# A change to a kernel

A Trainium2 kernel in raw Bass. Each change is traced through the code before it is run; then its result is given, and at the end why.

## The inputs

The reference program's inputs, by name, type and shape:

~~~text
x: float32 [8, 256, 1024]
condB_codebook: float32 [8]
itok_B_2_6: int32 [8]
L0_cond_weight: float32 [1024, 1024]
L0_cond_scale_log: float32 [1024, 8, 1]
L0_cond_lora_A: float32 [64, 1024]
L0_cond_lora_B: float32 [1024, 64]
L1_cond_W_gate: float32 [2752, 1024]
L1_cond_W_up: float32 [2752, 1024]
L1_cond_W_down: float32 [1024, 2752]
L1_cond_A_gate: float32 [1, 16, 16, 1024]
L1_cond_B_gate: float32 [1, 16, 2752, 16]
L1_cond_A_up: float32 [1, 16, 16, 1024]
L1_cond_B_up: float32 [1, 16, 2752, 16]
L1_cond_A_down: float32 [1, 16, 16, 2752]
L1_cond_B_down: float32 [1, 16, 1024, 16]
~~~

## The kernel

This version passes the check below. Parts that the changes do not touch are left out, as marked.

~~~python
import concourse.bass as bass
from concourse import mybir
from contextlib import ExitStack
import numpy as np
def cond_resid_kernel(
    nc: bass.Bass,
    x: bass.AP,
    codebook: bass.AP,
    adapter: bass.AP,
    weight: bass.AP,
    scale_log: bass.AP,
    lora_A: bass.AP,
# ... lines 13 to 23 left out
):
# ... lines 25 to 30 left out
    P = 128
    NB, SEQ, D = x.shape
    TOK = NB * SEQ
    KD = D // P
    CH = 512
    NC = TOK // CH
# ... lines 37 to 39 left out
    NJ = -(-F1 // P)
    FH = F1 - (NJ - 1) * P
    NR = A_gate.shape[1]
    R = A_gate.shape[2]
    BR = NB * R
    CB = CH // SEQ
    CR = CB * R
    RL = lora_A.shape[0]
    LEVELS = codebook.shape[0]
    NT = LEVELS - 1
    GR = scale_log.shape[1]
    HALF = CH
    SCALE0 = 32.0 / 64.0
    SCALE1 = 0.5
    Q = 32
    NI = P // Q
    DI = D // NI
# ... lines 57 to 75 left out
    def sem(name, stack):
        return stack.enter_context(nc.semaphore(name))
    with ctx:
        def keep(name, shape, dt):
            return ctx.enter_context(nc.sbuf_tensor(name, shape, dt))
        half_of = keep("half_of", [P, CB], f32)
# ... lines 82 to 84 left out
        st = ctx
        XBYTES = 7 * KD // 2 * CH * 4
# ... lines 87 to 95 left out
        qsum = place("qsum", [P, D], f32, S0 + 16384)
        eff = place("eff", [P, D], f32, S0 + 20480)
        lw = place("lw", [P, D], f32, S0 + 24576)
        la = place("la", [P, D], f32r, S0 + 28672)
# ... lines 100 to 108 left out
        lb = place("lb", [P, 2, RL], f32, S0 + 78336)
        minus = place("minus", [P, P], f32r, S0 + 78848)
        lbT = place("lbT", [P, 2, P], f32r, S0 + 79360)
        scale = place("scale", [P, KD, GR], f32, S0 + 80384)
        rscale = place("rscale", [P, KD, GR], f32, S0 + 80640)
        cb = place("cb", [P, LEVELS], f32, S0 + 80896)
# ... lines 115 to 124 left out
        bankA = pb2("bankA")
        bank7 = pb("bank7")
        bank5 = pb("bank5")
        bankC = pb2("bankC")
# ... lines 129 to 143 left out
        s_cb = sem("s_cb", st)
        s_la = sem("s_la", st)
        s_ophi = sem("s_ophi", st)
        s_lalo = sem("s_lalo", st)
        s_lb0 = sem("s_lb0", st)
# ... lines 149 to 171 left out
        s_main = sem("s_main", st)
# ... lines 173 to 184 left out
        TURN = {oc: i for i, oc in enumerate(ORDER)}
        LAST0, LAST1 = TURN[KD - 1, 0], TURN[KD - 1, 1]
# ... lines 187 to 190 left out
        NIT = NC // 2 * NJ
# ... lines 192 to 196 left out
        def wait(eng, s, n):
            if n > 0:
                eng.wait_ge(s, n)
        def rows_of(j):
            return P if j < NJ - 1 else FH
        def jof(it):
# ... lines 203 to 212 stand in the diff
        XORD = R11, T2, R21, T3, T1, T4, R22 = (0, 4, 2, 3, 1, 5, 6)
        xl_at, xh_at, ev_at = base, base + XBYTES, base + 2 * XBYTES
# ... lines 215 to 218 left out
        ev = place("ev", [P, 2, 4, CH], f32, 2 * XBYTES)
# ... lines 220 to 230 left out
        bs = place("bs", [P, 2, 2, 2 * P], f32r, S0 + 44032)
# ... lines 232 to 237 left out
        s2a = place("s2a", [P, CH], f32, S0 + 69120)
        ts = place("ts", [P, 2, 2, CH], f32r, S0 + 71168)
# ... lines 240 to 246 stand in the diff
        B11, B12, B21, B22 = range(4)
        dt_ = aux("dt", [P, 4, CH], f32, 2)
        araw = aux("araw", [P, 4, DI], f32, 2)
        atr = aux("atr", [P, 4, DI], f32, 4)
        OUT = (bank1[:, :], bankA[:, 1, :], bankA[:, 0, :], bank7[:, :], bank5[:, :], bankC[:, 1, :], bankC[:, 0, :])
        PORD = (M7, M5, M6, M1, M2, M4, M3)
# ... lines 253 to 273 left out
        ADAPT = {M2: (0, 0), M3: (0, 1), M7: (1, 1), M4: (1, None)}
# ... lines 275 to 332 left out
        s_ev = sem("p1_ev", st)
# ... lines 334 to 340 left out
        s_z = sem("p1_z", st)
# ... lines 342 to 348 left out
        s_bs = [sem(f"p1_bs{i}", st) for i in range(2)]
        s_an = sem("p1_an", st)
# ... lines 351 to 357 stand in the diff
        s_mk = sem("p1_mk", st)
        s_fl = sem("p1_fl", st)
        s_lad = sem("p1_lad", st)
        s_xtl = sem("p1_xtl", st)
        s_xsum = sem("p1_xsum", st)
# ... lines 363 to 367 left out
        s_raw = [sem(f"p1_raw{i}", st) for i in range(3)]
        s_dst = [sem(f"p1_dst{i}", st) for i in range(4)]
# ... lines 370 to 384 left out
        with nc.Block() as block:
            @block.sync
            def _(sp):
# ... lines 388 to 417 left out
                def store_wa():
# ... lines 419 to 421 left out
                    for m in range(2):
                        for n in range(4):
                            half, kh = ((0, 0), (1, 0), (1, 1), (0, 1))[n]
# ... lines 425 to 437 left out
                def load_an(it):
                    h, j = it // NJ, jof(it)
                    wait(sp, s_ar, it)
                    for half in range(2):
                        for i in range(NI):
                            i_ = min(i, rows_of(j) // Q - 1)
                            sp.dma_start(an[i * Q:(i + 1) * Q, half, :, :],
                                         Ad_d[2 * h * CR:2 * (h + 1) * CR, f_at(half, j) + i_ * Q:f_at(half, j) + (i_ + 1) * Q]
                                         .rearrange("(t c) r -> c t r", t=2)).then_inc(s_an, 16)
                def store_bs(it, g):
# ... lines 448 to 459 stand in the diff
                def load_x(q):
                    s = XORD[q]
# ... lines 462 to 464 left out
                    if s in (R11, R21):
                        src = XR_d[2, (0 if s == R11 else KH):(KH if s == R11 else KD), :, :]
# ... lines 467 to 502 left out
                def store_s(it, n):
                    h, j = it // NJ, jof(it)
                    rows = rows_of(j)
                    sp.wait_ge(s_as, 4 * it + n + 1)
                    sp.dma_start(LT_d[(M5, M6, M3, M7)[n], h, j, 0:rows, :],
                                 (s1a[:, :], s2a[:, :], s2a[:, :], ev[:, 1, 1, :])[n][0:rows, :]).then_inc(s_sst[n], 16)
# ... lines 509 to 544 left out
                def load_rb(pi, h, signal):
                    t, half = ADAPT[PORD[pi]]
# ... lines 547 to 555 left out
                    sp.dma_start(opl[FH:P, R_AT[NJ - 1], :].bitcast(f32), src).then_inc(signal, 16)
# ... lines 557 to 561 left out
                def load_lb(o):
                    for i in range(NI):
                        rows = lora_B[i * DI + o * Q:i * DI + (o + 1) * Q, None, :]
                        sp.dma_start(lb[i * Q:(i + 1) * Q, :, :], rows.to_broadcast([Q, 2, RL])).then_inc(s_lb, 16)
# ... lines 566 to 573 stand in the diff
                    c, kh = m // 2, m % 2
# ... lines 575 to 581 left out
                for i in range(NI):
                    sp.dma_start(scale[i * Q:(i + 1) * Q, 1:KD, :],
                                 scale_log[i * DI + Q:(i + 1) * DI].rearrange("(o r) g u -> r o (g u)", r=Q)).then_inc(s_scr, 16)
# ... lines 585 to 603 left out
                def store_x1(i):
                    o, c = ORDER[i]
                    sp.wait_ge(s_x1t, i + 1)
                    sp.dma_start(XR_d[c, o, :, :], x1t_st[:, i % 2, :]).then_inc(s_x1tst[i % 2], 16)
# ... lines 608 to 612 left out
                for i in range(LAST0):
# ... lines 614 to 628 left out
                    store_x1(i)
# ... lines 630 to 639 stand in the diff
                store_x1(LAST1)
# ... lines 641 to 646 left out
                store_x1(TURN[KD - 2, 2])
                store_x1(TURN[KD - 1, 2])
                store_bs(0, 0)
                store_x1(TURN[KD - 2, 3])
                store_x1(TURN[KD - 1, 3])
# ... lines 652 to 657 stand in the diff
                        sp.wait_ge(s_pd, u)
                        for k in LFIRST.get(u, ()):
                            load_l(k)
                        for k in RFIRST.get(u, ()):
                            load_r(0, k)
                    late_b = it % NJ in (0, 1)
                    if m == 0 and 0 < it < NIT and p == (4 if it % NJ == 1 else 0):
# ... lines 665 to 673 left out
                    if (mm, p) == (7, 1):
# ... lines 675 to 682 stand in the diff
                        if it + 1 < NIT:
# ... lines 684 to 742 left out
            def _(gp):
# ... lines 744 to 761 left out
                def act_sum(it, n):
                    r = slice(0, rows_of(jof(it)))
                    a11, a12, a21, a22 = (ev[r, 1, n_, :] for n_ in range(4))
                    if n == 0:
                        gp.wait_ge(s_av, 3 * it + 3)
                        wait(gp, s_sst[0], 16 * it)
                        ins = tt(s1a[r, :], a12, a22, ALU.add)
                    elif n == 1:
                        gp.wait_ge(s_as, 4 * it + 1)
                        wait(gp, s_sst[2], 16 * it)
                        ins = tt(s2a[r, :], s1a[r, :], a11, ALU.subtract)
                    elif n == 2:
                        gp.wait_ge(s_sst[1], 16 * (it + 1))
                        gp.wait_ge(s_as, 4 * it + 2)
                        ins = tt(s2a[r, :], a21, s2a[r, :], ALU.subtract)
                    else:
                        gp.wait_ge(s_al, 4 * it + 3)
                        ins = tt(a12, a11, a12, ALU.subtract)
# ... lines 780 to 835 left out
                gp.memset(ad[:, :, :, :, :, :].bitcast(f32), 0.0).then_inc(s_z, 1)
                for u in range(END + 7):
                    mm, p, it, m = split(u)
                    if u == 1:
# ... lines 840 to 851 stand in the diff
                        act_sum(it - 1, 0)
# ... lines 853 to 855 left out
                    if 7 * m + p == turn[2] and after:
# ... lines 857 to 874 left out
            def _(act):
                def hi(v):
                    mm, p, it, m = split(v)
                    rows = P
                    s, n = ((s_tr, 1), (s_sum, 2), (s_tr, 4), (s_sum, 3), (s_sum, 1), (s_tr, 3), (s_sum, 4))[p]
                    if s is s_tr:
                        block_ready(act, mm, n)
                    else:
                        act.wait_ge(s, 4 * mm + n)
                    wait(act, s_pd, v - RING + 1)
                    nc.scalar.copy(rh[:, v % RING, 0:KH * rows], wsrc(mm, RSRC[p])).then_inc(s_hi, 1)
                def x_hi(h, q):
                    s = XORD[q]
                    if s in (R11, R21, R22):
                        act.wait_ge(s_x[q], 16 * (h + 1))
# ... lines 890 to 896 stand in the diff
                        ins = nc.scalar.copy(xh[:, s, k:k + 2, :], xr[:, s, k:k + 2, :])
                        ins.then_inc(s_xhi, 1)
                def load_wa(mm):
# ... lines 900 to 905 left out
                    if h == 1:
                        act.wait_ge(s_tlo, 4)
# ... lines 908 to 913 left out
                def b_hi(n):
                    act.wait_ge(s_bt, 2 * n + 2)
                    for g in range(2):
                        wait(act, s_bs[g], 96 * n)
                    w = 2 * rows_of(jof(n))
                    nc.scalar.activation(bh[:, 0:w], bt[:, 0:w], ACT.Copy, scale=SCALE1).then_inc(s_bh, 1)
                def a_hi(n):
                    it, q = n // 4, n % 4
                    r = slice(0, rows_of(jof(it)))
                    act.wait_ge(s_av, 3 * it + (1, 2, 3, 3)[q])
                    wait(act, s_tdm, n)
# ... lines 925 to 937 stand in the diff
                        act.wait_ge(s_dtr, 4 * 5)
                    else:
                        for i in range(4):
                            act.wait_ge(s_dst[i], 16 * NJ)
                    for t in range(2):
                        nc.scalar.copy(td_s[2 * t * CR:(2 * t + 1) * CR, :], bankT[(2 * t + 1) * CR:(2 * t + 2) * CR, :]).then_inc(s_mk, 1)
                def store_raw(it, q):
                    h, j = it // NJ, jof(it)
                    r = slice(0, rows_of(j))
                    act.wait_ge(s_av, 3 * it + q + 1)
                    act.dma_start(LT_d[(M1, M4, M2)[q], h, j, r, :], ev[r, 1, (0, 3, 2)[q], :]).then_inc((s_a11, s_a22, s_a21)[q], 16)
                def act_tail(u, at_):
                    mm, p, it, m = split(u)
# ... lines 951 to 964 stand in the diff
                def load_res(n, part):
                    q, h, t = RES[n]
                    if part == 0:
                        wait(act, s_res, n - 1)
# ... lines 969 to 974 left out
                def rb_hi(pi):
                    act.wait_ge(s_rb, 16 * sum(prod in ADAPT for prod in PORD[:pi + 1]))
                    nc.scalar.copy(oph[FH:P, R_AT[NJ - 1], :], opl[FH:P, R_AT[NJ - 1], :].bitcast(f32)).then_inc(s_rbh, 1)
                def r_hi(pi, k):
                    rows = k_rows(PORD[pi], k)
                    act.wait_ge(s_r[k], r_count(pi, k))
                    nc.scalar.copy(oph[0:rows, R_AT[k], :], opl[0:rows, R_AT[k], :].bitcast(f32)).then_inc(s_rh, 1)
                def l_hi(n):
# ... lines 983 to 991 stand in the diff
                    act.dma_start(nat[0][:, kh, :, :],
                                  x_tok[0:CH, kh * CH:(kh + 1) * CH].rearrange("(t p) d -> p t d", p=P)).then_inc(s_xn[0][kh], 16)
                def lb_hi(o):
                    act.wait_ge(s_trL, o + 1)
                    act.wait_ge(s_delta, o)
                    nc.scalar.copy(lbT[:, 0, :], bankB(o)).then_inc(s_lbhi, 1)
                def nat_hi(u):
                    act.wait_ge(s_trX, u + 1)
                    nc.scalar.copy(lxh[u // KD][:, u % KD, :], bank_of(u)).then_inc(s_hiX, 1)
# ... lines 1001 to 1018 left out
                def bd_copy(o):
                    act.wait_ge(s_trM, o + 1)
                    if o > 0:
                        act.wait_ge(s_bdst, 16 * o)
                    nc.scalar.activation(bd_st[:, :], bankM[:, 0:P], ACT.Copy, scale=SCALE1).then_inc(s_bd, 1)
# ... lines 1024 to 1038 left out
                for i in range(LAST0):
                    for k in range(KD):
# ... lines 1041 to 1045 left out
                        for o in range(1, KD):
# ... lines 1047 to 1050 left out
                            if g == BUILD[o] + LATER[o] and o < KD - 1:
                                if o + 2 < KD:
                                    lb_hi(o + 2)
                                bd_copy(o - 1)
                    out_x1(i)
                bd_copy(KD - 2)
# ... lines 1057 to 1070 stand in the diff
                out_x1(TURN[KD - 2, 3])
                x_hi(0, 2)
                out_x1(TURN[KD - 1, 3])
                x_hi(0, 3)
                for u in range(END):
# ... lines 1076 to 1078 left out
                    if RING <= u + RING - 1 < 7 * NM:
                        hi(u + RING - 1)
                    if u <= 2:
                        x_hi(0, u + 4)
                    if 7 * (NM // 2) - 4 <= u < 7 * (NM // 2) + 3:
                        x_hi(1, u - 7 * (NM // 2) + 4)
                    if p == 5 and mm in (4, 5):
# ... lines 1086 to 1096 stand in the diff
                        act.wait_ge(s_ar, it + 1)
                        wait(act, s_tdm, 4 * it)
                        wait(act, s_z, 1)
                        for t in range(2):
                            ins = nc.scalar.copy(ad[:, :, t, t, 0, :], ar[:, :, t, :])
                        ins.then_inc(s_adh, 1)
                    if live and p == 0:
                        act.wait_ge(s_pd, u + 1)
                        wait(act, s_ev, 4 * (mm - 1) + 1)
                        if m == 0:
                            wait(act, s_ad, it)
                        nc.scalar.copy(tm[:, :], bank1[:, :]).then_inc(s_t, 1)
                    if live and first(it):
# ... lines 1110 to 1117 stand in the diff
                        if live and m == 1 and p == 0:
                            silu(it, 2)
                    if live and m == 1 and p in (3, 5) and not first(it):
                        store_raw(it, p // 2 - 1)
                    for x_ in SPLIT.get(u, ()):
# ... lines 1123 to 1146 left out
            def _(dve):
                dv = nc.vector
                def w_tr(mm, n):
                    half, kh = ((0, 0), (1, 0), (1, 1), (0, 1))[n]
# ... lines 1151 to 1154 left out
                    if n in (0, 2):
                        wait(dve, s_wst[n], 16 * mm)
                    wait(dve, s_sum, 4 * (mm - 1) + (3, 3, 3, 4)[n])
                    wait(dve, s_lo, 7 * (mm - 1) + (1, 4, 6, 7)[n])
                    src = wn[:, half * (rows // Q):(half + 1) * (rows // Q), kh * DI // 2:(kh + 1) * DI // 2].rearrange("p a (k r) -> p k a r", r=Q)
                    dv.transpose(wsrc(mm, n), src).then_inc(s_tr, 1)
                def lo(v):
                    mm, p, it, m = split(v)
                    rows = P
                    dve.wait_ge(s_hi, v + 1)
                    dv.tensor_tensor(rl[:, v % RING, 0:KH * rows], wsrc(mm, RSRC[p]),
                                     rh[:, v % RING, 0:KH * rows].bitcast(f32), ALU.subtract).then_inc(s_lo, 1)
# ... lines 1167 to 1173 stand in the diff
                                         xh[:, s, k:k + 2, :].bitcast(f32), ALU.subtract).then_inc(s_xlo, 1)
                def take(mm, p):
                    it, m = mm // 2, mm % 2
                    r = slice(0, P)
                    e = ev[r, m, :, :]
                    dve.wait_ge(s_pd, 7 * mm + p + 1)
                    if p == 2:
                        dve.wait_ge(s_t, mm + 1)
                        if m == 1:
                            wait(dve, s_a11, 16 * it)
                            wait(dve, s_sst[3], 16 * it)
                        else:
                            wait(dve, s_av, 3 * it)
                        dv.tensor_tensor(e[:, 0:2, :], bankA[r, :, :], tm[r, None, :].to_broadcast([r.stop, 2, CH]),
                                         ALU.add).then_inc(s_ev, 1)
                    if p == 3:
                        if m == 1:
                            wait(dve, s_a21, 16 * it)
                            wait(dve, s_as, 4 * it)
                        dve.wait_ge(s_ev, 4 * mm + 1)
                        dv.tensor_tensor(e[:, 2, :], bank7[r, :], e[:, 1, :], ALU.add).then_inc(s_ev, 1)
                    if p == 4:
                        if m == 1:
                            wait(dve, s_a22, 16 * it)
                        dve.wait_ge(s_ev, 4 * mm + 2)
# ... lines 1199 to 1204 stand in the diff
                    dve.wait_ge(s_bn, 64 * (n + 1))
                    for g in range(2):
                        wait(dve, s_bs[g], 96 * n)
                    w = 2 * rows_of(jof(n))
                    dv.transpose(bt[:, 0:w], bn[:, 0:w // Q, :].rearrange("p a r -> p (a r)")).then_inc(s_bt, 2 if first(n) else 1)
                def b_sub(n):
# ... lines 1211 to 1214 left out
                    dv.tensor_tensor(bt[2 * CR:4 * CR, 0:b], bt[2 * CR:4 * CR, 0:b], bt[2 * CR:4 * CR, b:2 * b],
                                     ALU.subtract).then_inc(s_bt, 1)
                def b_lo(n):
                    dve.wait_ge(s_bh, n + 1)
                    w = 2 * rows_of(jof(n))
                    dv.scalar_tensor_tensor(out=bt[:, 0:w].bitcast(f32r), in0=bt[:, 0:w], scalar=SCALE1,
# ... lines 1221 to 1227 stand in the diff
                        dve.wait_ge(s_x[3], 16)
# ... lines 1229 to 1274 stand in the diff
                    base = 2 * MK * h
                    rows = [slice(i * CR, (i + 1) * CR) for i in range(4)]
                    for t in range(2):
                        mine = rows[2 * t]
                        dve.wait_ge(s_mk, base + 2)
                        dv.tensor_tensor(td_s[mine, :], bankT[mine, :], td_s[mine, :], ALU.add).then_inc(s_mk, 1)
                def make_td(h, t):
                    mine = slice(2 * t * CR, (2 * t + 1) * CR)
                    dve.wait_ge(s_mk, 2 * MK * h + 4)
                    for b in range(CB):
                        part = td_s[mine, b * SEQ:(b + 1) * SEQ]
                        ins = dv.tensor_scalar(part, part, half_of[mine, b:b + 1], None, ALU.mult)
                    ins.then_inc(s_mk, 1)
                def ad_lo(it):
                    dve.wait_ge(s_adh, it + 1)
                    for t in range(2):
                        ins = dv.tensor_tensor(ad[:, :, t, t, 1, :], ar[:, :, t, :], ad[:, :, t, t, 0, :].bitcast(f32),
# ... lines 1292 to 1305 left out
                def dve_tail(u, at_):
                    mm, p, it, m = split(u)
                    for q in range(3):
                        if (7 * m + p) == at_[q] and 0 <= it - 1 < NIT:
                            a_lo(4 * (it - 1) + q + 1)
# ... lines 1311 to 1337 left out
                def evict(r, t, nres):
# ... lines 1339 to 1341 left out
                    for q in TARGETS[PORD[r // 2]]:
                        c = c_tile(q, r % 2, t)
                        if r < 2:
                            ins = dv.tensor_copy(c, BANK2[r % 2][t])
                        else:
                            ins = dv.tensor_tensor(c, BANK2[r % 2][t], c, ALU.add)
                    ins.then_inc(s_ev2, 1)
                nconst = [0]
                def lb_lo(o):
                    if o > 0:
                        dve.wait_ge(s_lbhi, o)
                    dv.tensor_tensor(lbT[:, 1, :], bankB(o), lbT[:, 0, :].bitcast(f32), ALU.subtract).then_inc(s_lblo, 1)
                def settle(ins):
                    nconst[0] += 1
                    ins.then_inc(s_dc, 1)
                    dve.wait_ge(s_dc, nconst[0])
# ... lines 1358 to 1367 stand in the diff
                settle(dv.tensor_scalar_max(thr[:, 1:2], thr[:, 0:1], 1e-8))
                settle(dv.reciprocal(thr[:, 2:3], thr[:, 1:2]))
                settle(dv.tensor_scalar(cbt[:, :], cb[:, :], thr[:, 2:3], None, ALU.mult))
# ... lines 1371 to 1376 stand in the diff
                lb_lo(0)
                def t(i):
# ... lines 1379 to 1469 left out
                    w_tr(0, n)
                lo(0)
# ... lines 1472 to 1489 stand in the diff
                    if RING <= u + RING - 2 < 7 * NM:
                        lo(u + RING - 2)
# ... lines 1492 to 1495 left out
                    if (mm, p) == (6, 3):
                        dve.wait_ge(s_wa, 16 * NI * 4)
# ... lines 1498 to 1501 left out
                    if 0 <= mm < NM and first(it) and p in (4, 6):
                        ts_lo(it // NJ, m, p // 6)
                    if u <= 3:
                        x_lo(0, u + 3)
                    if 7 * (NM // 2) - 3 <= u < 7 * (NM // 2) + 4:
# ... lines 1507 to 1515 stand in the diff
                    if m == 0 and 0 <= it + 1 < NIT:
                        n = it + 1
                        if p == (5 if late_b else 3):
                            b_tr(n)
                        if p == (6 if late_b else 4):
                            b_sub(n)
# ... lines 1522 to 1528 stand in the diff
                                         an[:, :, :, :].rearrange("p f t r -> p (f t r)")).then_inc(s_ar, 1)
                        if p == 6 and it % NJ != NJ - 1:
# ... lines 1531 to 1543 left out
                    if mm == NM // 2 + 4 and p in (3, 4):
                        make_td(0, p - 3)
# ... lines 1546 to 1570 stand in the diff
                        else:
                            r_lo(0, int(x_[1:]))
# ... lines 1573 to 1604 left out
            def _(pe):
                te = nc.tensor
                OPND = (R11, T2, R21, T3, T1, T4, R22)
                def product(u, signal):
                    mm, p, it, m = split(u)
                    for k in range(KH):
                        cols = slice(k * P, (k + 1) * P)
# ... lines 1612 to 1617 left out
                def ts_ready(h, m, t):
                    pe.wait_ge(s_ts, 4 * h + 2 * m + t + 1)
                    pe.wait_ge(s_tlo, 4 * h + 2 * m + t + 1)
                def lora(u):
                    mm, p, it, m = split(u)
                    h, rows = it // NJ, rows_of(jof(it))
                    half, t = {2: (0, 0), 4: (1, 1), 5: (1, 0), 6: (0, 1)}[p]
                    ts_ready(h, m, t)
# ... lines 1626 to 1641 stand in the diff
                    rows = rows_of(j)
                    half, t = ((0, 0), (1, 1), (0, 1), (1, 0))[q]
# ... lines 1644 to 1646 left out
                    begin, end = first(it) and q == 0, it % NJ == NJ - 1 and q == 3
                    if begin:
                        wait(pe, s_mk, 4 * h)
                    lhs = ad[0:rows, half, t, :, :, :].rearrange("p s h n -> p (s h n)")
                    te.matmul(bankT[:, :], lhs, ah[0:rows, :], start=begin, stop=False)
                    te.matmul(bankT[:, :], lhs, al[0:rows, :], start=False, stop=end).then_inc(s_tdm, 1)
                def td_at(u, at_):
                    mm, p, it, m = split(u)
                    for q in range(4):
                        if 7 * m + p == at_[q] and 0 <= it - 1 < NIT:
                            td(4 * (it - 1) + q)
# ... lines 1658 to 1693 left out
                def nat_minus(u):
                    pe.wait_ge(s_hiX, u + 1)
                    te.matmul(bank_of(u), minus[:, :], lxh[u // KD][:, u % KD, :], start=False, stop=True,
                              skip_group_check=True).then_inc(s_neg, 1)
# ... lines 1698 to 1708 left out
                def ident_add(o):
                    pe.wait_ge(s_dq, QS * o + 2)
                    for i in range(NI):
                        h, at_ = (i * DI + o * Q) // HALF, (i * DI + o * Q) % HALF
                        last = te.matmul(bankD[h][:, at_:at_ + Q], minus2[:, :], minus[:, i * Q:(i + 1) * Q], start=False, stop=True,
                                         skip_group_check=True)
# ... lines 1715 to 1777 left out
                        bd_tr(KD - 1)
# ... lines 1779 to 1793 stand in the diff
                        wait(pe, s_ev, 4 * (mm - 1) + (0, 1, 1, 2, 3, 4, 4)[p])
                    if u == 4:
                        pe.wait_ge(s_x1t, NORD)
                    product(u, first(it) or p in (0, 1, 3))
                    if not first(it) and p in (2, 4, 5, 6):
                        lora(u)
                for n in range(NSTEP):
# ... lines 1801 to 1809 left out
                    for t in range(TT):
# ... lines 1811 to 1818 left out
                        out_ = BANK2[r % 2][t]
# ... lines 1820 to 1846 left out
~~~

## The check

Each version is built for the chip and then run in the instruction-level simulator with its race detector on. The run must end, and the outputs must be finite and agree with the reference within bounds. A version can fail by a data race, a semaphore race, a deadlock, NaN or inf, wrong values, a read of memory that it has not written, or a refusal by the build. The simulator fills memory that was never written with NaN and refuses most reads of bytes that still belong to an earlier tile. The race detector takes semaphore waits and drains, with what follows from them, as order. Queue order serves between TensorE's matmuls and transposes, except in the row-tile case below; on another engine it does not order a compute instruction's write after an earlier compute instruction's read, whatever the distance. It also counts as data races, when nothing orders them, two engines on one PSUM bank and 32-partition quadrant, reads included; two matmuls from different row tiles of one tiling mode into one bank and quadrant; and two Pool instructions in which different Q7 cores both read or both write the same 16 partitions, the cores being counted from each operand's start partition. A wait on an engine's compute instruction covers its earlier compute instructions. Most reads of SBUF or PSUM bytes last written under another tensor's name are refused, padding included.

## Change 1, to the kernel above

~~~diff
--- before.py
+++ after.py
@@ -203,10 +203,8 @@
             return (it - 1) % NJ
         def first(it):
             return it % NJ == 0
-        LATE = ((0, 0, 0), (2, 1, 0), (3, 1, 1), (1, 0, 1))
-        LATE_BANK = ((bankC[0:FH, 1, :], bankC[0:FH, 0, :], bankA[0:FH, 1, :], bankA[0:FH, 0, :]),
-                     (bank7[0:FH, :], bank5[0:FH, :], bankC[0:FH, 1, :], bankC[0:FH, 0, :]))
-        LATE_AT = {8: (0, 0), 9: (0, 1), 11: (0, 2), 12: (0, 3), 14: (1, 0), 15: (1, 1), 16: (1, 2), 17: (1, 3)}
+        RIDE = {8: 0, 14: 1}
+        LATE = {10: 0, 16: 1}
         def f_at(half, j):
             return j * 2 * P + half * rows_of(j)
         s_tdst = sem("s_tdst", ctx)
@@ -240,7 +238,6 @@
         ad = place("ad", [P, 2, 2, 2, 2, Q], f32r, S0 + 79360)
         def aux(name, shape, dt, at):
             return nc.alloc_sbuf_tensor_at(name, shape, dt, offset=aux_at + at * CH * 4)
-        tx = aux("tx", [P, CH], f32, 2)
         td_s = aux("td_s", [P, CH], f32, 0)
         xt = aux("xt", [P, 4, CH // 2], f32, 0)
         dn = aux("dn", [P, D // Q, Q], f32, 0)
@@ -351,7 +348,6 @@
         s_ar = sem("p1_ar", st)
         s_adh = sem("p1_adh", st)
         s_ad = sem("p1_ad", st)
-        s_tc = sem("p1_tc", st)
         s_th = sem("p1_th", st)
         s_tlo = sem("p1_tlo", st)
         s_ts = sem("p1_ts", st)
@@ -448,12 +444,13 @@
                     wait(sp, s_bl, it + 1)
                     wait(sp, s_pd, 7 * (2 * (it - 1) + g + 1))
                     if it % NJ == 1:
-                        sp.wait_ge(s_lad, 8 * (it // NJ) + 4 * (g + 1))
+                        sp.wait_ge(s_fl, 4 * (it // NJ) + 2 * g + 2)
                     for t in range(2):
                         q = 2 * t + g
                         for blk in range(3):
                             src, w = bh[:, :].bitcast(f32) if blk < 2 else bt[:, :], 2 * rows_of(jof(it))
-                            sp.dma_start(bs[blk * CR:(blk + 1) * CR, g, t, 0:w].bitcast(f32),
+                            at_ = (0, CR, 3 * CR)[blk]
+                            sp.dma_start(bs[at_:at_ + CR, g, t, 0:w].bitcast(f32),
                                          src[q * Q:(q + 1) * Q, 0:w]).then_inc(s_bs[g], 16)
                 def load_raw(c, o0, o1, s, signal):
                     sp.dma_start(xr[:, s, 0:o1 - o0, :], XR_d[c, o0:o1, :, :].rearrange("k p n -> p k n")).then_inc(signal, 16)
@@ -566,8 +563,11 @@
                 def load_weight(o):
                     for i in range(NI):
                         sp.dma_start(lw[i * Q:(i + 1) * Q, :], weight[i * DI + o * Q:i * DI + (o + 1) * Q, :]).then_inc(s_lw, 16)
+                sp.dma_start(cb[:, :], codebook.rearrange("(o n) -> o n", o=1).to_broadcast([P, LEVELS])).then_inc(s_cb, 16)
+                for i in range(NI):
+                    sp.dma_start(lb[i * Q:(i + 1) * Q, :, :],
+                                 lora_B[i * DI:i * DI + Q, None, :].to_broadcast([Q, 2, RL])).then_inc(s_lb0, 16)
                 sp.dma_start(qsum[0:RL, :], lora_A).then_inc(s_la, 16)
-                sp.dma_start(cb[:, :], codebook.rearrange("(o n) -> o n", o=1).to_broadcast([P, LEVELS])).then_inc(s_cb, 16)
                 for i in range(NI):
                     sp.dma_start(scale[i * Q:(i + 1) * Q, 0, :], scale_log[i * DI:i * DI + Q].rearrange("r g u -> r (g u)")).then_inc(s_sc, 16)
                 def load_nat(m):
@@ -630,10 +630,11 @@
                 sp.wait_ge(s_gat1, 3 * NB * 16)
                 load_bn(0)
                 load_bd(KD - 1)
-                store_x1(LAST0)
                 stored(sp, KH * NC)
+                sp.wait_ge(s_main, LAST0 + 1)
                 load_raw(0, 0, KH, 0, s_x[0])
                 load_raw(1, 0, KH, 3, s_x[3])
+                store_x1(LAST0)
                 stored(sp, TURN[KD - 2, 0] + 1)
                 load_raw(0, KH, KD - 1, 2, s_x[2])
                 store_bd(KD - 2)
@@ -652,6 +653,8 @@
                 store_bs(0, 1)
                 load_bn(1)
                 load_an(0)
+                def sums_at(it):
+                    return (6, 7, 8, 10) if first(it - 1) else (1, 2, 4, 8) if it == NJ else (1, 2, 4, 6)
                 for u in range(END):
                     mm, p, it, m = split(u)
                     if u in LFIRST or u in RFIRST:
@@ -675,8 +678,8 @@
                         store_wa()
                     if 7 * (NM // 2 - 1) <= u < 7 * (NM // 2):
                         load_x(u - 7 * (NM // 2 - 1))
-                    if 0 <= it - 1 < NIT and 7 * m + p in ((5, 6, 7, 9) if first(it - 1) else (1, 2, 4, 6)):
-                        store_s(it - 1, ((5, 6, 7, 9) if first(it - 1) else (1, 2, 4, 6)).index(7 * m + p))
+                    if 0 <= it - 1 < NIT and 7 * m + p in sums_at(it):
+                        store_s(it - 1, sums_at(it).index(7 * m + p))
                     if m == 1 and p == 4 and it != NJ - 1:
                         if it + 2 < NIT:
                             load_bn(it + 2)
@@ -840,12 +843,12 @@
                         stored(gp, NORD)
                         gp.wait_ge(s_bdst, 16 * KD)
                         gp.wait_ge(s_sum, 4)
-                        gp.memset(ts[3 * CR:P, :, :, :].bitcast(f32), 0.0).then_inc(s_z, 1)
+                        gp.memset(ts[2 * CR:3 * CR, :, :, :].bitcast(f32), 0.0).then_inc(s_z, 1)
                         gp.wait_ge(s_z, 2)
-                        gp.memset(bs[3 * CR:P, :, :, :].bitcast(f32), 0.0).then_inc(s_z, 1)
+                        gp.memset(bs[2 * CR:3 * CR, :, :, :].bitcast(f32), 0.0).then_inc(s_z, 1)
                         gp.wait_ge(s_z, 3)
                     after = 0 <= it - 1 < NIT
-                    turn = (4, 4, 6, 8) if first(it - 1) else (1, 1, 3, 5)
+                    turn = (5, 5, 7, 9) if first(it - 1) else (1, 1, 3, 7) if it == NJ else (1, 1, 3, 5)
                     if p == 0 and 0 <= mm < NM:
                         w_s4(mm)
                     if 7 * m + p == turn[0] and after:
@@ -890,7 +893,7 @@
                         if h == 0 and s != R11:
                             act.wait_ge(s_last, 1 + (s == R22))
                     elif h == 0:
-                        act.wait_ge(s_xsum, {T1: 1, T3: 2, T2: 3, T4: 4}[s])
+                        act.wait_ge(s_xsum, {T1: 1, T2: 2, T4: 3, T3: 4}[s])
                     else:
                         act.wait_ge(s_x[q], 16 + 16 * (s == T3))
                     for k in range(0, KH, 2):
@@ -925,13 +928,15 @@
                     nc.scalar.copy(ah[r, :], ev[r, 1, (0, 3, 1, 2)[q], :]).then_inc(s_ah, 1)
                 def ts_hi(h, m, t):
                     n = 4 * h + 2 * m + t
-                    act.wait_ge(s_tc, n + 1)
+                    act.wait_ge(s_ev, 4 * 2 * NJ * h + 4 * m + (1, 3)[t])
                     if n == 0:
                         act.wait_ge(s_bdst, 16 * KD)
                         stored(act, NORD)
-                    mine = tx[2 * CR:3 * CR, :]
-                    nc.scalar.copy(ts[2 * CR:3 * CR, t, m, :], mine).then_inc(s_th, 1)
-                    nc.scalar.copy(ts[0:CR, t, m, :], mine).then_inc(s_ts, 1)
+                    for rows, signal in ((slice(FH, P), s_th), (slice(0, CR), s_ts)):
+                        for b in range(CB):
+                            cols = slice(b * SEQ, (b + 1) * SEQ)
+                            ins = nc.scalar.activation(ts[rows, t, m, cols], ev[FH:P, m, 3 * t, cols], ACT.Copy, scale=half_of[FH:P, b:b + 1])
+                        ins.then_inc(signal, 1)
                 def td_copy(h):
                     act.wait_ge(s_tdm, 4 * NJ * (h + 1))
                     if h == 0:
@@ -951,14 +956,14 @@
                     if 0 <= it - 1 < NIT:
                         if 7 * m + p in at_:
                             a_hi(4 * (it - 1) + at_.index(7 * m + p) + 1)
-                        if first(it - 1) and m == 0 and p in (3, 4, 5):
-                            store_raw(it - 1, p - 3)
+                        if first(it - 1) and m == 0 and p in (4, 5, 6):
+                            store_raw(it - 1, p - 4)
                         if not first(it - 1) and m == 0 and p == 1:
                             store_raw(it - 1, 2)
                 def silu(it, n):
                     r = slice(0, rows_of(jof(it)))
                     if first(it):
-                        act.wait_ge(s_lad, 8 * (it // NJ) + (1, 3, 4)[n])
+                        act.wait_ge(s_lad, 2 * (it // NJ) + 1)
                     act.wait_ge(s_ev, 4 * 2 * it + (1, 3, 4)[n])
                     q = (slice(0, 1), slice(3, 4), slice(1, 3))[n]
                     nc.scalar.activation(ev[r, 0, q, :], ev[r, 0, q, :], ACT.Silu).then_inc(s_sg, 1)
@@ -983,9 +988,6 @@
                     rows = k_rows(PORD[n // NJ // 2], n % NJ)
                     act.wait_ge(s_l[n % NL], 16 * (n // NL + 1))
                     nc.scalar.copy(oph[0:rows, L_AT[n % NL], :], opl[0:rows, L_AT[n % NL], :].bitcast(f32)).then_inc(s_lh, 1)
-                for i in range(NI):
-                    act.dma_start(lb[i * Q:(i + 1) * Q, :, :],
-                                  lora_B[i * DI:i * DI + Q, None, :].to_broadcast([Q, 2, RL])).then_inc(s_lb0, 16)
                 for i in range(NI):
                     act.dma_start(lw[i * Q:(i + 1) * Q, :], weight[i * DI:i * DI + Q, :]).then_inc(s_lw0, 16)
                 for kh in range(2):
@@ -1057,14 +1059,14 @@
                 hi(0)
                 out_x1(LAST0)
                 hi(1)
+                hi(2)
+                b_hi(0)
                 out_x1(LAST1)
-                x_hi(0, 0)
-                bd_copy(KD - 1)
-                b_hi(0)
-                hi(2)
                 hi(3)
                 hi(4)
                 load_wa(1)
+                x_hi(0, 0)
+                bd_copy(KD - 1)
                 out_x1(TURN[KD - 2, 2])
                 out_x1(TURN[KD - 1, 2])
                 x_hi(0, 1)
@@ -1086,11 +1088,11 @@
                         load_wa(NH + mm - 4)
                     if live and m == 1 and p == 4 and not first(it):
                         a_hi(4 * it)
-                    if 0 <= it - 1 < NIT and first(it - 1) and (m, p) == (0, 2):
+                    if 0 <= it - 1 < NIT and first(it - 1) and (m, p) == (0, 3):
                         a_hi(4 * (it - 1))
                     if (mm, p) == (NM // 2 + 1, 3):
                         td_copy(0)
-                    act_tail(u, (5, 7, 9) if first(it - 1) else (0, 4, 7) if it == NJ else (0, 3, 6))
+                    act_tail(u, (6, 8, 10) if first(it - 1) else (2, 5, 8) if it == NJ else (0, 3, 6))
                     if (m, p) == ((1, 0) if it % NJ in (0, 1) else (0, 5)) and it + 1 < NIT:
                         b_hi(it + 1)
                     if live and m == 1 and p == (5 if it % NJ == 1 else 4):
@@ -1110,8 +1112,8 @@
                         if (m, p) == (1, 6):
                             for n in range(3):
                                 silu(it, n)
-                        if p in (4, 6):
-                            ts_hi(it // NJ, m, p // 6)
+                        if p in (3, 5):
+                            ts_hi(it // NJ, m, p // 5)
                     else:
                         if live and m == 0 and p in (3, 5):
                             silu(it, p // 2 - 1)
@@ -1167,7 +1169,7 @@
                 def x_lo(h, q):
                     s = XORD[q]
                     if h == 0:
-                        dve.wait_ge(s_xsum, {R11: 1, T3: 2, T2: 4, T1: 3, R21: 4, R22: 3, T4: 4}[s])
+                        dve.wait_ge(s_xsum, {R11: 1, T2: 3, R21: 3, T3: 4, T1: 2, T4: 3, R22: 4}[s])
                     for k in range(0, KH, 2):
                         dve.wait_ge(s_xhi, 2 * (7 * h + q) + k // 2 + 1)
                         dv.tensor_tensor(xl[:, s, k:k + 2, :], xr[:, s, k:k + 2, :],
@@ -1199,6 +1201,8 @@
                         dv.tensor_tensor(e[:, 1:4:2, :], bank5[r, None, :].to_broadcast([r.stop, 2, CH]), e[:, 1:3, :],
                                          ALU.add).then_inc(s_ev, 1)
                     if p == 6:
+                        if first(it):
+                            dve.wait_ge(s_fl, 4 * (it // NJ) + 2 * m + 1)
                         dve.wait_ge(s_ev, 4 * mm + 3)
                         dv.tensor_tensor(e[:, 1:3, :], bankC[r, :, :], e[:, 1:3, :], ALU.add).then_inc(s_ev, 1)
                 def b_tr(n):
@@ -1221,7 +1225,7 @@
                                             in1=bh[:, 0:w].bitcast(f32), op0=ALU.mult, op1=ALU.subtract).then_inc(s_bl, 1)
                 def x_sum(n):
                     r = [xr[:, s, :, :] for s in range(7)]
-                    out_, a, b = ((T1, T3, R11), (T3, R22, T3), (T2, R22, T1), (T4, R21, T2))[n]
+                    out_, a, b = ((T1, T3, R11), (T2, R22, T1), (T4, R21, T2), (T3, R22, T3))[n]
                     if n == 0:
                         dve.wait_ge(s_main, LAST0 + 1)
                         dve.wait_ge(s_x[0], 16)
@@ -1229,46 +1233,35 @@
                     if n == 1:
                         dve.wait_ge(s_x[6], 16)
                         dve.wait_ge(s_last, 2)
-                    if n == 3:
+                    if n == 2:
                         dve.wait_ge(s_x[2], 16)
-                        dve.wait_ge(s_xsum, 3)
-                    elif n > 0:
-                        dve.wait_ge(s_xsum, 1)
+                    if n > 0:
+                        dve.wait_ge(s_xsum, min(n, 2))
                     dv.tensor_tensor(r[out_], r[a], r[b], ALU.subtract).then_inc(s_xsum, 1)
                 def a_lo(n):
                     it, q = n // 4, n % 4
                     r = slice(0, rows_of(jof(it)))
                     dve.wait_ge(s_ah, n + 1)
                     dv.tensor_tensor(al[r, :], ev[r, 1, (0, 3, 1, 2)[q], :], ah[r, :].bitcast(f32), ALU.subtract).then_inc(s_al, 1)
-                def ts_mask(h, m, t):
-                    n = 4 * h + 2 * m + t
-                    dve.wait_ge(s_ev, 4 * 2 * NJ * h + 4 * m + (1, 3)[t])
-                    wait(dve, s_tlo, n)
-                    wait(dve, s_ts, n)
-                    if n == 4:
-                        for i in range(4):
-                            dve.wait_ge(s_dst[i], 16 * 5)
-                        for i in range(3):
-                            dve.wait_ge(s_raw[i], 16 * 5)
-                    dv.tensor_tensor(tx[2 * CR:3 * CR, :].rearrange("p (b s) -> p b s", b=CB),
-                                     ev[FH:P, m, 3 * t, :].rearrange("p (b s) -> p b s", b=CB),
-                                     half_of[FH:P, :, None].to_broadcast([CR, CB, SEQ]), ALU.mult).then_inc(s_tc, 1)
                 def ts_lo(h, m, t):
                     dve.wait_ge(s_th, 4 * h + 2 * m + t + 1)
-                    mine = slice(2 * CR, 3 * CR)
-                    dv.tensor_tensor(ts[CR:2 * CR, t, m, :], tx[mine, :], ts[mine, t, m, :].bitcast(f32), ALU.subtract).then_inc(s_tlo, 1)
-                def late_add(h, m, i):
-                    n = 8 * h + 4 * m + i
-                    b = LATE[i][0]
-                    dve.wait_ge(s_fl, n + 1)
+                    for b in range(CB):
+                        cols = slice(b * SEQ, (b + 1) * SEQ)
+                        ins = dv.scalar_tensor_tensor(out=ts[CR:2 * CR, t, m, cols], in0=ev[FH:P, m, 3 * t, cols],
+                                                      scalar=half_of[FH:P, b:b + 1], in1=ts[FH:P, t, m, cols].bitcast(f32),
+                                                      op0=ALU.mult, op1=ALU.subtract)
+                    ins.then_inc(s_tlo, 1)
+                def late_add(h, m):
+                    dve.wait_ge(s_fl, 4 * h + 2 * m + 2)
                     dve.wait_ge(s_ev, 4 * 2 * NJ * h + 4 * (m + 1))
-                    dv.tensor_tensor(ev[0:FH, m, b, :], LATE_BANK[m][i], ev[0:FH, m, b, :], ALU.add).then_inc(s_lad, 1)
+                    e = ev[0:FH, m, 0:4:3, :]
+                    dv.tensor_tensor(e, bankC[0:FH, :, :], e, ALU.add).then_inc(s_lad, 1)
                 def gated(it, n):
                     r = slice(0, rows_of(jof(it)))
                     q = (slice(0, 1), slice(3, 4), slice(1, 3))[n]
                     dve.wait_ge(s_ev, 4 * (2 * it + 1) + (1, 3, 4)[n])
                     if first(it):
-                        dve.wait_ge(s_lad, 8 * (it // NJ) + 4 + (1, 3, 4)[n])
+                        dve.wait_ge(s_lad, 2 * (it // NJ) + 2)
                     dve.wait_ge(s_sg, 3 * it + n + 1)
                     dv.tensor_tensor(ev[r, 1, q, :], ev[r, 1, q, :], ev[r, 0, q, :], ALU.mult).then_inc(s_av, 1)
                 def take_td(h):
@@ -1358,10 +1351,6 @@
                 dve.wait_ge(s_const, 2)
                 settle(dv.tensor_reduce(out=half_of[:, :], in_=msk[:, :].rearrange("p (b j) -> p b j", b=CB),
                                       axis=AX_X, op=ALU.add))
-                dve.wait_ge(s_la, 16)
-                dv.tensor_copy(la[0:RL, :], qsum[0:RL, :]).then_inc(s_ophi, 1)
-                dve.wait_ge(s_ophi, 1)
-                dv.tensor_tensor(la[RL:P, :], qsum[0:RL, :], la[0:RL, :].bitcast(f32), ALU.subtract).then_inc(s_lalo, 1)
                 dve.wait_ge(s_cb, 16)
                 settle(dv.scalar_tensor_tensor(out=cbt[:, :], in0=cb[:, :], scalar=-1.0, in1=cb[:, :], op0=ALU.mult, op1=ALU.max))
                 settle(dv.reduce_max(thr[:, 0:1], cbt[:, :], AX_X))
@@ -1371,6 +1360,10 @@
                 settle(dv.tensor_tensor(step[:, 0:NT], cbt[:, 0:NT], cbt[:, 1:LEVELS], ALU.add))
                 settle(dv.tensor_scalar(thr[:, 0:NT], step[:, 0:NT], 0.5, None, ALU.mult))
                 settle(dv.tensor_tensor(step[:, 0:NT], cbt[:, 1:LEVELS], cbt[:, 0:NT], ALU.subtract))
+                dve.wait_ge(s_la, 16)
+                dv.tensor_copy(la[0:RL, :], qsum[0:RL, :]).then_inc(s_ophi, 1)
+                dve.wait_ge(s_ophi, 1)
+                dv.tensor_tensor(la[RL:P, :], qsum[0:RL, :], la[0:RL, :].bitcast(f32), ALU.subtract).then_inc(s_lalo, 1)
                 dve.wait_ge(s_trL, 1)
                 dv.tensor_copy(lbT[:, 0, :], bankB(0)).then_inc(s_ophi, 1)
                 dve.wait_ge(s_ophi, 2)
@@ -1472,18 +1465,19 @@
                 b_tr(0)
                 b_sub(0)
                 lo(1)
+                lo(2)
                 b_lo(0)
-                lo(2)
                 lo(3)
                 lo(4)
                 x_sum(0)
                 x_lo(0, 0)
-                for n in range(1, 4):
-                    x_sum(n)
+                x_sum(1)
+                x_sum(2)
                 w_tr(1, 0)
                 w_tr(1, 1)
                 x_lo(0, 1)
                 x_lo(0, 2)
+                x_sum(3)
                 for u in range(END):
                     mm, p, it, m = split(u)
                     r = slice(0, rows_of(jof(it)))
@@ -1507,9 +1501,9 @@
                         x_lo(1, u - 7 * (NM // 2) + 3)
                     if m == 1 and p == 5 and 0 <= it < NIT and not first(it):
                         a_lo(4 * it)
-                    if 0 <= it - 1 < NIT and first(it - 1) and (m, p) == (0, 3):
+                    if 0 <= it - 1 < NIT and first(it - 1) and (m, p) == (0, 4):
                         a_lo(4 * (it - 1))
-                    dve_tail(u, (5, 7, 9) if first(it - 1) else (1, 5, 8) if it == NJ else (1, 4, 7))
+                    dve_tail(u, (6, 8, 10) if first(it - 1) else (4, 6, 9) if it == NJ else (1, 4, 7))
                     late_b = it % NJ in (0, 1)
                     if late_b and (m, p) == (1, 1):
                         b_lo(it + 1)
@@ -1522,7 +1516,7 @@
                         if p == 6 and not late_b:
                             b_lo(n)
                     if m == 1 and 0 <= it < NIT:
-                        if p == (4 if it % NJ == 1 else 3):
+                        if p == (5 if it % NJ == 1 else 3):
                             dve.wait_ge(s_an, 128 * (it + 1))
                             dve.wait_ge(s_ev, 4 * mm + 1)
                             dv.transpose(tm[:, 0:P],
@@ -1546,25 +1540,25 @@
                     if 0 <= mm < NM:
                         second = it % NJ == 1
                         h = it // NJ
-                        if u % (14 * NJ) in LATE_AT:
-                            late_add(h, *LATE_AT[u % (14 * NJ)])
+                        if u % (14 * NJ) in RIDE:
+                            take(mm - 1, 6)
+                        if u % (14 * NJ) in LATE:
+                            late_add(h, LATE[u % (14 * NJ)])
                         if second and m == 0:
-                            if p in (1, 2, 3):
-                                gated(it - 1, p - 1)
+                            for n in {2: (0, 1), 3: (2,)}.get(p, ()):
+                                gated(it - 1, n)
                             for n in {3: (2, 3), 4: (4,), 6: (6,)}.get(p, ()):
                                 take(mm, n)
                         elif second:
-                            for n in {3: (2,), 4: (3, 4), 6: (6,)}.get(p, ()):
+                            for n in {4: (2, 3), 5: (4,), 6: (6,)}.get(p, ()):
                                 take(mm, n)
                             if p > 3:
                                 gated(it, p - 4)
                         else:
-                            if p in (2, 3, 4, 6):
+                            if p in (2, 3, 4) or p == 6 and not first(it):
                                 take(mm, p)
                             if m == 1 and p in (2, 4, 6) and not first(it):
                                 gated(it, p // 2 - 1)
-                            if first(it) and p in (3, 5):
-                                ts_mask(h, m, p // 5)
                     for x_ in SPLIT.get(u, ()):
                         if x_[0] == "l":
                             l_lo(int(x_[1:]))
@@ -1626,16 +1620,20 @@
                     pe.wait_ge(s_bs[m], 96 * (it + 1))
                     te.matmul(OUT[p][0:rows, :], bs[:, m, t, half * rows:(half + 1) * rows], ts[:, t, m, :],
                               start=False, stop=True).then_inc(s_pd, 1)
-                def late_lora(h, m, i):
-                    b, half, t = LATE[i]
+                def short_lora(bank, h, m, half, t, begin):
+                    ts_ready(h, m, t)
+                    pe.wait_ge(s_bs[m], 96 * (NJ * h + 1))
+                    return te.matmul(bank, bs[:, m, t, half * FH:(half + 1) * FH], ts[:, t, m, :],
+                                     start=begin, stop=True, skip_group_check=not begin)
+                def ride_lora(h, m):
                     if h == 0 and m == 0:
                         pe.wait_ge(s_z, 3)
-                    ts_ready(h, m, t)
-                    pe.wait_ge(s_bs[m], 96 * (NJ * h + 1))
-                    pe.wait_ge(s_ev, 4 * 2 * NJ * h + ((4, 4, 5, 5), (6, 7, 8, 8))[m][i])
-                    te.matmul(LATE_BANK[m][i],
-                              bs[:, m, t, half * FH:(half + 1) * FH], ts[:, t, m, :],
-                              start=True, stop=True).then_inc(s_fl, 1)
+                    short_lora(OUT[5][0:FH, :], h, m, 1, 0, False)
+                    short_lora(OUT[6][0:FH, :], h, m, 0, 1, False).then_inc(s_fl, 1)
+                def late_lora(h, m):
+                    pe.wait_ge(s_ev, 4 * 2 * NJ * h + 4 * m + 4)
+                    short_lora(bankC[0:FH, 0, :], h, m, 0, 0, True)
+                    short_lora(bankC[0:FH, 1, :], h, m, 1, 1, True).then_inc(s_fl, 1)
                 def td(n):
                     it, q = n // 4, n % 4
                     h, j = it // NJ, jof(it)
@@ -1779,15 +1777,16 @@
                 for u in range(0, 7 * NM):
                     mm, p, it, m = split(u)
                     h = it // NJ
-                    td_at(u, (5, 7, 9, 11) if first(it - 1) else (0, 4, 7, 10) if it == NJ else (0, 3, 6, 9))
-                    if u % (14 * NJ) in LATE_AT:
-                        late_lora(h, *LATE_AT[u % (14 * NJ)])
+                    td_at(u, (6, 8, 10, 12) if first(it - 1) else (2, 5, 8, 11) if it == NJ else (0, 3, 6, 9))
+                    if u % (14 * NJ) in RIDE:
+                        ride_lora(h, RIDE[u % (14 * NJ)])
+                    if u % (14 * NJ) in LATE:
+                        late_lora(h, LATE[u % (14 * NJ)])
                     pe.wait_ge(s_lo, u + 1)
                     if mm in (0, NM // 2):
                         pe.wait_ge(s_xlo, 2 * (7 * h + p + 1))
-                    late = {12: 1, 13: 2, 15: 3, 16: 4, 17: 5, 18: 6, 19: 7, 20: 8}.get(u % (14 * NJ), 0)
-                    if late:
-                        pe.wait_ge(s_lad, 8 * h + late)
+                    if u % (14 * NJ) in (12, 13, 19, 20):
+                        pe.wait_ge(s_lad, 2 * h + u % (14 * NJ) // 7)
                     if p == 0:
                         wait(pe, s_t, mm)
                     else:
~~~

### Trace

1. Hunks in order.
   - RIDE {8:0, 14:1} and LATE {10:0, 16:1} replace LATE_BANK and LATE_AT; `tx` and `s_tc` go.
   - `store_bs` gets a new `s_fl` guard and puts block 2 at 3*CR.
   - SP issues `cb` and `lb` first; `load_raw` precedes `store_x1(LAST0)` behind an `s_main` wait.
   - Sum turns, stores and memset rows (2*CR:3*CR) shift.
   - `x_hi`/`x_lo` waits and the `x_sum` order change.
   - `ts_hi`/`ts_lo` read `ev` directly; `late_add` covers two banks.
   - `s_lad` thresholds, a/td turns, take turns, the prologue order and PE `ride_lora`/`late_lora` change.

2. Layout of `bs` and `ts`. `src[q*Q:(q+1)*Q]` feeds CR rows, so CR = Q = 32. `ts[slice(FH, P)]` stands in for a CR block, and `ev[FH:P]` paired with CR rows, so FH = 96 = 3*CR. `ts` holds hi at 0:32, lo at 32:64, zero at 64:96, hi at 96:128. `bs` holds bh, bh, zero, bl. The product is bh·hi + bh·lo + bl·hi, the same three terms. All 128 partitions are written under their own names. `ride_lora(0,0)` waits `s_z` 3, and later readers follow on PE.

3. Operand legality of `ts_lo`: in0, in1 and scalar all start at partition 96, so the different-quadrant case of the Trainium skill's VectorE page does not arise. The output starts at 32. The ACTIVATE takes a [32,1] scale, which is legal. `half_of` was written by DVE before any `s_ev` increment, so the `s_ev` wait covers it.

4. Is `ev` rewritten under `ts_hi`? t=0 reads index 0 after `s_ev`+1; t=1 reads index 3 after +3. Take 4 writes 1 and 3, take 6 writes 1 and 2, and `late_add` writes only rows 0:96. The next iteration's takes follow `gated`, which waits `s_sg`, an ACT instruction later than `ts_hi`. At h=1, `ts_hi` waits `s_ev` of take(2NJ,2), which waited `s_pd` past all earlier lora reads and follows every earlier `ts_lo`. Apart from its `s_ev` wait, which now stands in `ts_hi`, the removed mask waits guarded only `tx`.

5. `s_fl` and `s_lad` by hand, h=0. u=8 ride gives fl 1; u=10 late gives 2; u=14 ride gives 3; u=16 late gives 4. `take(0,6)` waits 1, `late_add(0)` waits 2, `take(1,6)` waits 3, `late_add(1)` waits 4. PE waits `2*h + u//7`: 12 and 13 want 1, 19 and 20 want 2. `store_bs(1,g)` wants 2 and 4. All agree, and h=1 adds 4 and 2.

6. Values. Take 6 adds bankC[0] to e[1] and bankC[1] to e[2]. The ride puts (half 1, t 0) in OUT[5] = bankC[1] and (0,1) in OUT[6] = bankC[0]. The old table had b=2 as (1,0) and b=1 as (0,1). Late puts (0,0) to e[0] and (1,1) to e[3], also as before. The ride has start=False; its bits were set by the u=5 and u=6 products in the same banks and nothing touched bankC since, so it adds. Late waits `s_ev` 4m+4, then starts anew, one group per bank. The u=12 and u=19 products wait for `late_add`. No bank is shared between PE and DVE meanwhile.

7. Can the ride deadlock? `ts_hi(0,0,1)` at ACT u=5 needs `s_ev` 3 (DVE u=4); `ts_lo` is at DVE u=6; PE u=8 rides; DVE u=8 takes. PE u=7 and u=8 need only `s_t` and `s_ev` 1. For m=1: take(1,2) u=9, take(1,4) u=11, ts_hi u=10 and 12, ts_lo u=11 and 13, ride u=14. `silu` at ACT u=13 needs `s_lad` 1 from DVE u=10. This closes.

8. Tail of it=0. `late_add(1)` and gated 0 and 1 at DVE u=16, gated 2 at u=17; a_hi(0) ACT u=17, a_lo(0) u=18, td(0) PE u=20; then a_hi(1)/a_lo(1) at 20, td(1) and the next pair at 22, td(2) and the third at 24, td(3) at 26. Sum 3 on Pool u=23 needs `s_al` 3 (u=22), the store is at SP u=24, and take(3,2) is at DVE u=25. Does take(3,3) overwrite e[2] under a_lo(3)? It waits `s_ev` 13, whose instruction follows a_lo(3), so the read is covered. ACT u=24 `store_raw(1,0)` waits gated(1,0) on DVE u=25, but a_hi(3) precedes it on ACT. ACT u=25 a_hi(4) waits td(3), which PE reaches without ACT's later work. The transpose into `tm` moves to u=26, after take(3,2) at u=25.

9. it=NJ. td at 2, 5, 8, 11; a_hi at 2, 5, 8; a_lo at 4, 6, 9; Pool sum 3 at 7 wants a_lo of 6; its store is at 8, take at 9. `td_copy(0)` at ACT relative 10 waits td at PE 11; PE 10 late needs only DVE 8, and a_lo at DVE 9 needs ACT 8. No cycle.

10. `x_sum`: T1 = T3-R11, T2 = R22-T1, T4 = R21-T2, T3 = R22-T3. The last no longer precedes the others, yet none of them reads T3 after n=0. Counts for the in-place `x_lo`: R11 1, T1 2, T2 3, R21 3, T4 3, R22 4, T3 4, each the last use. `x_hi` counts equal the writers. `x_sum(3)` comes after x_lo of T2 and R21, which it does not read. ACT's x_hi(0,2) precedes x_hi(0,3), so no cycle.

11. `load_raw` moved: slots 0 and 3 need the operand reads done, and `s_main` LAST0+1 says so; their source is covered by `stored(sp, KH*NC)`. `store_x1(LAST0)` follows. The `la` block moved within DVE keeps `s_ophi` 1 then 2, and the `settle` count is unchanged.

12. Prologue: `b_hi(0)` and `hi(2)` now precede `out_x1(LAST1)`. Does `bh` or ring slot 2 share bytes with operands of the last product? Their placements are left out; printed waits (`s_bt`, `s_hi`) form no cycle, since DVE does b_tr and b_sub after lo(0) alone. Nothing printed shows a conflict, though this stays the least supported point.

13. Weighing: the counts, banks, values and cycles agree. The riskiest new access is the ride onto evicted-later bankC, closed by `dve.wait_ge(s_fl, 4 * (it // NJ) + 2 * m + 1)`. The remaining doubt is the hidden overlay of step 12. The forecast is a pass.

Verdict before the run: it passes the check (chance of passing: 79 in 100).

### Result

The version passed the check.

## Why change 1 passed

A near version deadlocked:

~~~text
DeadlockException: Deadlock detected!
simulate(): machine quiescent with 13 timeline(s) still parked — deadlock:
  Core 0: DVE waits for an instruction of its own.
  Core 0: DVE is stuck at I-7334 (TensorTensor, kernel.py:1189): p1_av (Sem211) is 2 and must be >= 3. DVE I-7345 (TensorTensor, kernel.py:1266) would add 1, but comes 6 instructions after this wait, on the same engine; 63 more instructions would add to it.
  Core 0: SP is stuck at I-476 (DMACopy, kernel.py:504): p1_as (Sem215) is 0 and must be >= 1. PL I-2824 (TensorTensor, kernel.py:771) would add 1, but PL is stuck at it; 87 more instructions would add to it.
[cut]
~~~

From that version to this one:

~~~diff
--- before.py
+++ after.py
@@ -1517,5 +1517,5 @@
                             b_lo(n)
                     if m == 1 and 0 <= it < NIT:
-                        if p == (4 if it % NJ == 1 else 3):
+                        if p == (5 if it % NJ == 1 else 3):
                             dve.wait_ge(s_an, 128 * (it + 1))
                             dve.wait_ge(s_ev, 4 * mm + 1)
@@ -1546,6 +1546,6 @@
                             late_add(h, LATE[u % (14 * NJ)])
                         if second and m == 0:
-                            if p in (2, 3, 4):
-                                gated(it - 1, p - 2)
+                            for n in {2: (0, 1), 3: (2,)}.get(p, ()):
+                                gated(it - 1, n)
                             for n in {3: (2, 3), 4: (4,), 6: (6,)}.get(p, ()):
                                 take(mm, n)
~~~

Before the change DVE gated iteration 0 at p = 1, 2 and 3 of mm = 2. Now the one `late_add` for m = 1 stands at u = 16, and `gated` of iteration 0 waits for `s_lad` 2, which it raises, so the gating cannot begin before u = 16 and DVE must fit it around the takes. `take` with p == 2 and m == 0 runs `wait(dve, s_av, 3 * it)`, so take(2,2) needs `s_av` 3. It is issued at u = 17 (p = 3).

`for n in {2: (0, 1), 3: (2,)}.get(p, ())` places gated(0,0) and gated(0,1) at u = 16 and gated(0,2) at u = 17. These lines stand before the take line of the same branch, so all three `s_av` increments precede the wait.

The near version gave gated p = 2, 3, 4. At u = 17 only two increments had been made, and gated(0,2) stood at u = 18, behind the wait. The message says exactly this: `p1_av` is 2 and must be >= 3, and the DVE instruction that would add 1 comes 6 instructions later on the same engine. The rule comes from the code and the message: an in-order engine cannot pass its own wait.

The other differing line is the transpose into `tm`. It waits `s_ev` 4*mm+1 and comes before the takes in the loop body. At mm = 3 it needs 13, which take(3,2) adds at p = 4. At p = 4 it would block its own increment; at p = 5 it does not. The near run stopped earlier, so that second deadlock is not run.

On a chip. No chip run of this version is shown, and a pass in the simulator leaves that open.

The trace in hindsight. The forecast was right. Step 8 came closest. It placed gated 0 and 1 at u = 16, gated 2 at u = 17, and the transpose at u = 26 after take(3,2) at u = 25. It never set gated 2 against take(2,2)'s wait for `s_av` 3 in that same slot, so the tightest order went unchecked.

Step 7 is false in "PE u=7 and u=8 need only `s_t` and `s_ev` 1": PE also waits `s_lo` 8 and 9, and the ride waits `s_ts`, `s_tlo`, `s_bs` and `s_z`. Step 9's "PE 10 late needs only DVE 8" holds in effect: `short_lora` also waits `s_ts`, `s_tlo` and `s_bs[0]` there, but the ride on PE at 8 has already passed waits on the same counts.

Step 12, and step 11 on `s_main`, rested on left-out lines; the result settles their doubt in the simulator.

To carry over. When work is shifted to later slots of an in-order engine, check for every wait in those slots that any increment made by the same engine is issued before it, including the order of calls within one loop body.
